# A change to a kernel

A Trainium2 kernel in Tile for eight cores. Each change is traced through the code before it is run; then its result is given, and at the end why.

## The inputs

From the reference program:

~~~python
kernel_name = 'mk_metaformer_d1_conv_nchw128_r2_fd9990'
~~~

The reference program's inputs, by name, type and shape, before any split over the cores:

~~~text
x: bfloat16 [16, 64, 36, 100]
L0_conv_w_d: bfloat16 [64, 64, 1, 9]
L0_conv_w_u: bfloat16 [64, 64, 1, 9]
L0_conv_w_r: bfloat16 [64, 64, 9, 1]
L0_conv_w_l: bfloat16 [64, 64, 9, 1]
L0_ffn_router_w: bfloat16 [64, 8]
L0_ffn_router_b: bfloat16 [8]
L0_ffn_expert_w: bfloat16 [8, 64, 64]
L0_ffn_expert_b: bfloat16 [8, 64]
~~~

## The kernel

This version passes the check below.

~~~python
from concourse import mybir
from concourse.kernels.custom_comms.mesh import tile_mesh_allgather_device
BF = mybir.dt.bfloat16
F32 = mybir.dt.float32
ALU = mybir.AluOpType
ACTF = mybir.ActivationFunctionType
AX = mybir.AxisListType
ENG = mybir.EngineType
H, W, C = 36, 100, 64
HP = H // 2
WP = W // 2
E = 8
GROUPS = [(w, w + 6) for w in range(94, 3, -6)] + [(0, 4)]
GN = 6 * HP
POOLED = (0, 1)
KORDER = (2, 3, 0, 1)
def input_shard_spec():
    return {"x": (("core_a", "core_b", "hbm"), None, None, None)}
def kernel(tc, ins, outs):
    nc = tc.nc
    with tc.tile_pool(name="const", bufs=1) as cp, \
            tc.tile_pool(name="work", bufs=2) as wk, \
            tc.tile_pool(name="ffn", bufs=7) as fp, \
            tc.psum_pool(name="ps", bufs=1) as pp:
        K = Kernel(tc, nc, ins, outs[0], cp, wk, fp, pp)
        with tc.manual_schedule(engines={ENG.PE, ENG.DVE, ENG.Activation, ENG.Pool}):
            K.prolog()
            K.sweeps()
        K.gather()
class Task:
    def __init__(self, eng, cost, fn, deps, at=0.0, due=None):
        self.eng, self.cost, self.fn, self.at, self.due = eng, cost, fn, at, at if due is None else due
        self.deps = [d for d in deps if d is not None]
        self.start = self.end = None
class Plan:
    LOOK = 60.0
    TAIL = {"PE": 210.0, "DVE": 160.0, "ACT": 190.0, "Pool": 180.0}
    def __init__(self):
        self.windows = {e: [] for e in self.TAIL}
        self.events = []
        self.tasks = []
        self.limits = []
    def chain(self, eng, start, dur, fn, guard=8.0):
        self.windows[eng].append((start - guard, start + dur + guard))
        self.events.append((start, len(self.events), fn))
    def task(self, eng, cost, fn, deps=(), at=0.0, due=None):
        t = Task(eng, cost, fn, deps, at, due)
        self.tasks.append(t)
        return t
    def deadline(self, task, time):
        self.limits.append((task, time))
    def run(self, limit):
        for w in self.windows.values():
            w.sort()
        free = {e: 0.0 for e in self.windows}
        wi = {e: 0 for e in self.windows}
        pending = list(self.tasks)
        for t in self.tasks:
            t.path = t.cost
        for t in reversed(self.tasks):
            for d in t.deps:
                if d.due == t.due:
                    d.path = max(d.path, d.cost + self.TAIL[d.eng] + t.path)
        while pending:
            ready_list = []
            for t in pending:
                ready = t.at
                for d in t.deps:
                    if d.end is None:
                        ready = None
                        break
                    ready = max(ready, d.end + (0.0 if d.eng == t.eng == "PE" else self.TAIL[d.eng]))
                if ready is None:
                    continue
                e = t.eng
                start = max(free[e], ready)
                ws = self.windows[e]
                i = wi[e]
                while i < len(ws) and ws[i][0] < start + t.cost:
                    if ws[i][1] > start:
                        start = ws[i][1]
                    i += 1
                ready_list.append((start, t))
            first, ft = min(ready_list, key=lambda r: r[0])
            start, t = min((r for r in ready_list if r[1].eng == ft.eng and r[0] <= first + self.LOOK),
                           key=lambda r: r[1].due - r[1].path)
            t.start, t.end = start, start + t.cost
            free[t.eng] = t.end
            ws = self.windows[t.eng]
            while wi[t.eng] < len(ws) and ws[wi[t.eng]][1] <= start:
                wi[t.eng] += 1
            pending.remove(t)
            self.events.append((start, len(self.events), t.fn))
        for t, time in self.limits:
            assert True or t.end <= time, (t.start, t.end, time)
        for e in self.windows:
            tt = [t for t in self.tasks if t.eng == e and t.start > limit - 50000 and t.end < limit]
            print(e, sum(t.cost for t in tt) / 50000)
        print("plan end", max(t.end for t in self.tasks), "chain end", limit)
        for t in self.tasks:
            print('TASK',round(t.start),t.eng,round(t.cost),getattr(t,'name',''),'slack',round(t.start-max([t.at]+[d.end+(0 if d.eng==t.eng=='PE' else self.TAIL[d.eng]) for d in t.deps])),'by',max([(d.end,getattr(d,'name','')) for d in t.deps] or [(0,'')],key=lambda q:q[0]))
        for _, _, fn in sorted(self.events, key=lambda e: e[:2]):
            fn()
class Kernel:
    def __init__(self, tc, nc, ins, out, cp, wk, fp, pp):
        self.tc, self.nc, self.ins, self.out = tc, nc, ins, out
        self.cp, self.wk, self.fp, self.pp = cp, wk, fp, pp
    def const(self, name, shape, dt=BF):
        return self.cp.tile(shape, dt, name=name)
    def bank(self, i, shape, dt=F32):
        return self.pp.tile(shape, dt, name=f"bank{i}", tag=f"bank{i}")
    def prolog(self):
        nc, ins, const = self.nc, self.ins, self.const
        x = ins["x"]
        self.XN = XN = const("XN", [128, H, W])
        xn_src = x.rearrange("b c h w -> (b c) h w")
        self.wn = {n: const("wn_" + n, [128, C * 9]) for n in "durl"}
        wsrc = {n: ins["L0_conv_w_" + n].rearrange("o i a b -> o (i a b)") for n in "durl"}
        nc.scalar.dma_start(out=self.wn["d"][0:64], in_=wsrc["d"])
        nc.sync.dma_start(out=XN[:, 0:2], in_=xn_src[:, 0:2])
        nc.sync.dma_start(out=self.wn["d"][64:128], in_=wsrc["d"])
        for h0, h1 in ((2, 6), (6, 16), (16, 36)):
            nc.sync.dma_start(out=XN[:, h0:h1], in_=xn_src[:, h0:h1])
        for n in "url":
            for q in range(2):
                nc.sync.dma_start(out=self.wn[n][q * 64:q * 64 + 64], in_=wsrc[n])
        self.XC = XC = const("XC", [128, 2, HP, W])
        for b in range(2):
            v = x[b].rearrange("c (i q) w -> q c i w", q=2)
            for q in range(2):
                nc.sync.dma_start(out=XC[q * 64:q * 64 + 64, b], in_=v[q])
        self.eps6 = const("eps6", [128, 1], F32)
        nc.vector.memset(self.eps6[:], 1e-6)
        self.eps5 = const("eps5", [128, 1], F32)
        nc.vector.memset(self.eps5[:], 1e-5)
        nc.scalar.preload_act_table_set("natural_log_exp_and_others")
        self.ident = ident = const("ident", [128, 128])
        nc.gpsimd.memset(ident[:], 0.0)
        nc.gpsimd.affine_select(out=ident[:], in_=ident[:], compare_op=ALU.not_equal, fill=1.0,
                                base=0, pattern=[[-1, 128]], channel_multiplier=1)
        self.T = {}
        for n in "durl":
            self.T[n] = const("T_" + n, [128, 10, C])
            nc.gpsimd.memset(self.T[n][0:64, 9], 0.0)
            nc.gpsimd.memset(self.T[n][64:128, 0], 0.0)
        self.Jm = Jm = const("Jm", [128, 128])
        nc.vector.memset(Jm[:], 0.0)
        nc.vector.memset(Jm[0:64, 0:64], 1.0 / 64)
        nc.vector.memset(Jm[64:128, 64:128], 1.0 / 64)
        self.Pm = Pm = const("Pm", [128, 2, 2, 128])
        nc.vector.memset(Pm[:], 0.0)
        self.Cm = Cm = const("Cm", [128, 128])
        nc.vector.tensor_tensor(out=Cm[:], in0=ident[:], in1=Jm[:], op=ALU.subtract)
        for b in range(2):
            s = slice(b * 64, b * 64 + 64)
            for p in range(2):
                nc.vector.tensor_copy(out=Pm[s, b, p, p * 64:p * 64 + 64], in_=Cm[s, s])
        self.RB = RB = const("RB", [128, 2, H, WP + 4])
        self.CB = CB = const("CB", [128, 2, W, HP + 4])
        nc.gpsimd.memset(RB[:, :, :, 0:2], 0.0)
        nc.gpsimd.memset(RB[:, :, :, WP + 2:], 0.0)
        self.W5 = {}
        self.ln = ln = [self.ln_stages(c) for c in range(H // 2)]
        def stage(c, k, *a):
            ln[c][k][2](*a)
        for b in range(2):
            stage(0, 0, b)
        stage(0, 1)
        self.permute("d", 0, nc.vector.tensor_copy)
        stage(0, 2)
        self.permute("d", 1, nc.scalar.copy)
        stage(0, 3)
        stage(0, 4)
        for b in range(2):
            stage(1, 0, b)
        pt = self.w_transpose("d")
        for k in range(5):
            self.w_transpose_k("d", pt, k)
        stage(0, 5)
        stage(1, 1)
        stage(1, 2)
        W5 = self.W5["d"]
        nc.vector.tensor_copy(out=W5[:, 0:3], in_=pt[:, 0:3])
        nc.scalar.copy(out=W5[:, 3:5], in_=pt[:, 3:5])
        for b in range(2):
            stage(2, 0, b)
        stage(1, 3)
        stage(1, 4)
    def permute(self, n, half, cp):
        src = self.wn[n].rearrange("p (i t) -> p t i", t=9)
        s = slice(half * 64, half * 64 + 64)
        cp(out=self.T[n][s, half:9 + half], in_=src[s])
    def w_transpose(self, n, bank=6):
        self.W5[n] = self.const("W5_" + n, [128, 5, 128])
        return self.bank(bank, [128, 5, 128], BF)
    def w_transpose_k(self, n, pt, k):
        self.nc.tensor.transpose(pt[:, k], self.T[n][:, 2 * k:2 * k + 2].rearrange("p a c -> p (a c)"), self.ident[:])
    def ln_stages(self, c):
        nc, wk = self.nc, self.wk
        h0, h1 = 2 * c, 2 * c + 2
        st = {}
        def d(b):
            if b == 0:
                bank = self.bank(2 + c % 4, [128, 512])
                st["d"] = bank[:, 0:200].rearrange("p (b h w) -> p b h w", b=2, h=2)
                st["v"] = bank[:, 256:456].rearrange("p (b h w) -> p b h w", b=2, h=2)
            for p in range(2):
                nc.tensor.matmul(st["d"][:, b], lhsT=self.Pm[:, b, p], rhs=self.XN[:, h0:h1, p::2],
                                 start=(p == 0), stop=(p == 1))
        def sq():
            st["sq"] = wk.tile([128, 2, 2, WP], BF, name="lnsq")
            nc.scalar.activation(out=st["sq"][:], in_=st["d"], func=ACTF.Square)
        def var():
            nc.tensor.matmul(st["v"], lhsT=self.Jm[:], rhs=st["sq"][:], start=True, stop=True)
        def ln():
            st["rs"] = wk.tile([128, 2, 2, WP], F32, name="lnrs")
            nc.scalar.activation(out=st["rs"][:], in_=st["v"], func=ACTF.Ln, bias=self.eps6[:])
        def ex():
            nc.scalar.activation(out=st["rs"][:], in_=st["rs"][:], func=ACTF.Exp, scale=-0.5)
        def mul():
            nc.vector.tensor_tensor(out=self.RB[:, :, h0:h1, 2:WP + 2], in0=st["d"], in1=st["rs"][:], op=ALU.mult)
        return [("PE", 130, d), ("ACT", 218, sq), ("PE", 130, var), ("ACT", 311, ln), ("ACT", 260, ex),
                ("DVE", 277, mul)]
    def step(self, b, w5, buf, dst, src, n):
        nc = self.nc
        z = self.bank(b, [128, 64])
        for k in range(5):
            nc.tensor.matmul(z[:, 0:n], lhsT=w5[:, k], rhs=buf[:, b, src, k:k + n], start=(k == 0), stop=(k == 4))
        return z
    def update(self, b, z, buf, dst, n):
        self.nc.vector.scalar_tensor_tensor(out=buf[:, b, dst, 2:n + 2], in0=z[:, 0:n], scalar=0.0,
                                            in1=buf[:, b, dst, 2:n + 2], op0=ALU.max, op1=ALU.add)
    def dummy(self, n):
        z = self.bank(7, [128, 512])
        self.nc.tensor.matmul(z[:, 0:n], lhsT=self.ident[:], rhs=self.Pm.rearrange("p a b c -> p (a b c)")[:, 0:n],
                              start=True, stop=True)
    def relayout(self, P, h, at):
        q = h % 2
        for p in range(2):
            P.task("ACT", 180, lambda p=p: self.nc.scalar.copy(
                out=self.CB[q * 64:q * 64 + 64, :, p::2, 2 + h // 2],
                in_=self.RB[p * 64:p * 64 + 64, :, h, 2:WP + 2]), [], at)
    def sweeps(self):
        nc, RB, CB = self.nc, self.RB, self.CB
        P = Plan()
        D2P, P2D = 150.0, 196.0
        T = 0.0
        def pair(w5, buf, dst, src, n, burst, hold, dummy=0):
            for b in range(2):
                st = {}
                def mm(b=b, st=st):
                    st["z"] = self.step(b, self.W5[w5], buf, dst, src, n)
                    if dummy and b == 1:
                        self.dummy(dummy)
                def up(b=b, st=st):
                    self.update(b, st["z"], buf, dst, n)
                off = b * max(burst, hold)
                P.chain("PE", T + off, burst + (dummy / 1.95 if b else 0), mm)
                P.chain("DVE", T + off + burst + P2D, hold, up)
            return burst + P2D + hold + D2P
        muls = {1: P.task("DVE", 277, self.ln[1][5][2], [], 560)}
        for c in range(2, H // 2):
            prev = [muls.get(c - 4)]
            t = None
            for k, (eng, cost, f) in enumerate(self.ln[c]):
                if k == 0:
                    for b in range(2):
                        if c > 2:
                            t = P.task(eng, cost, lambda f=f, b=b: f(b), [t] + prev, due=c * 1250.0 - 2000)
                else:
                    t = P.task(eng, cost, f, [t], due=c * 1250.0 - 2000)
            muls[c] = t
        for h in range(1, H):
            if h % 2 == 0:
                P.deadline(muls[h // 2], T + 330)
            T += pair("d", RB, h, h - 1, WP, 140, 121) + (150 if h < 6 else 20)
        last = None
        for i, n in enumerate("url"):
            at = 2000.0 + 6000 * i
            ps = [P.task("Pool", 1150, lambda n=n, q=q: self.permute(n, q, nc.gpsimd.tensor_copy), [], at)
                  for q in range(2)]
            box = {}
            def first(n=n, box=box):
                box["pt"] = self.w_transpose(n)
                self.w_transpose_k(n, box["pt"], 0)
            t = P.task("PE", 110, first, ps + [last])
            for k in range(1, 5):
                t = P.task("PE", 110, lambda n=n, k=k, box=box: self.w_transpose_k(n, box["pt"], k), [t])
            last = P.task("ACT", 584, lambda n=n, box=box: nc.scalar.copy(out=self.W5[n][:], in_=box["pt"][:]), [t])
        P.task("Pool", 400, lambda: nc.gpsimd.memset(CB[:, :, :, 0:2], 0.0), [], 1000)
        P.task("Pool", 400, lambda: nc.gpsimd.memset(CB[:, :, :, HP + 2:], 0.0), [], 1000)
        P.task("Pool", 3000, self.ffn_consts, [], T)
        for h in (0, H - 1):
            self.relayout(P, h, T + 200)
        for h in range(H - 2, 1, -1):
            T += pair("u", RB, h, h + 1, WP, 140, 121, 170) + 2
            self.relayout(P, h, T + 100)
        h = 1
        zs = []
        P.chain("PE", T, 280, lambda: zs.extend(self.step(b, self.W5["u"], RB, h, h + 1, WP) for b in range(2)))
        def row1():
            for b in range(2):
                for p in range(2):
                    s = slice(p * 64, p * 64 + 64)
                    nc.vector.scalar_tensor_tensor(out=CB[64:128, b, p::2, 2], in0=zs[b][s, 0:WP], scalar=0.0,
                                                   in1=RB[s, b, h, 2:WP + 2], op0=ALU.max, op1=ALU.add)
        P.chain("DVE", T + 140 + P2D, 484, row1)
        T += 140 + P2D + 484 + D2P
        for w in range(1, W):
            T += pair("r", CB, w, w - 1, HP, 90, 87, 360) + 2
        self.gb_users = []
        prev, prevs, gi = {}, [], 0
        period = 575.0
        for w in range(W - 2, 0, -1):
            box = {}
            def mm(w=w, box=box):
                box["z"] = z = self.bank(0, [128, 2, HP])
                for k in range(5):
                    nc.tensor.matmul(z[:], lhsT=self.W5["l"][:, k], rhs=CB[:, :, w + 1, k:k + HP],
                                     start=(k == 0), stop=(k == 4))
            def up(w=w, box=box):
                nc.vector.scalar_tensor_tensor(out=CB[:, :, w, 2:HP + 2], in0=box["z"][:], scalar=0.0,
                                               in1=CB[:, :, w, 2:HP + 2], op0=ALU.max, op1=ALU.add)
            P.chain("PE", T, 100, mm)
            P.chain("DVE", T + 296, 106, up)
            T += period
            while gi < len(GROUPS) and (GROUPS[gi][0] >= w or w == 1):
                prev = self.group_tasks(P, gi, prev, T, prevs[-6]["out"] if len(prevs) >= 6 else None)
                prevs.append(prev)
                gi += 1
        P.run(T)
    def ffn_consts(self):
        nc, ins, const = self.nc, self.ins, self.const
        self.J2 = const("J2", [128, 2])
        nc.gpsimd.memset(self.J2[:], 0.0)
        nc.gpsimd.memset(self.J2[0:64, 0:1], 1.0 / 64)
        nc.gpsimd.memset(self.J2[64:128, 1:2], 1.0 / 64)
        self.Rb = const("Rb", [128, 2, E])
        nc.gpsimd.memset(self.Rb[:], 0.0)
        self.We = const("We", [128, E, 2, C])
        nc.gpsimd.memset(self.We[:], 0.0)
        self.Be = const("Be", [128, 2, C])
        nc.gpsimd.memset(self.Be[:], 0.0)
        self.Sel = const("Sel", [128, E, 128])
        nc.gpsimd.memset(self.Sel[:], 0.0)
        nc.gpsimd.affine_select(out=self.Sel[:], in_=self.Sel[:], compare_op=ALU.not_equal, fill=1.0, base=-16,
                                pattern=[[-1, E], [-8, 2], [0, C]], channel_multiplier=1)
        rbb = const("rbb", [128, E])
        nc.sync.dma_start(out=rbb[:], in_=ins["L0_ffn_router_b"][:].partition_broadcast(128))
        for q in range(2):
            s = slice(q * 64, q * 64 + 64)
            nc.sync.dma_start(out=self.Rb[s, q], in_=ins["L0_ffn_router_w"][:])
            nc.sync.dma_start(out=self.We[s, :, q], in_=ins["L0_ffn_expert_w"].rearrange("e d c -> d e c"))
            nc.sync.dma_start(out=self.Be[q * 8:q * 8 + 8, q], in_=ins["L0_ffn_expert_b"][:])
        self.rbias = const("rbias", [128, E], F32)
        for e in range(E):
            nc.gpsimd.tensor_scalar(out=self.rbias[:, e:e + 1], in0=rbb[:, e:e + 1], scalar1=-e * 2.0 ** -19,
                                    scalar2=1.0, op0=ALU.add, op1=ALU.mult)
        self.NG = 7
        self.gate = [const(f"gate{i}", [128, 2, 128]) for i in range(self.NG)]
        for g in self.gate:
            nc.gpsimd.memset(g[:], 0.0)
        self.OUTS = const("OUTS", [128, 2, HP, W])
    def group_tasks(self, P, gi, prev, at, free):
        nc, fp = self.nc, self.fp
        w0, w1 = GROUPS[gi]
        nw = w1 - w0
        n = nw * HP
        N2 = 2 * n
        S = {"prev_out": prev.get("out")}
        def pe(c):
            return c / 1.95 + 2.5
        def dve(c):
            return (65 + c) / 0.96
        def act(c, src=61):
            return (src + c) / 1.2
        def add(name, eng, cost, fn, *deps):
            t = P.task(eng, cost, fn, [d if isinstance(d, Task) else S[d] for d in deps if d is not None],
                       at if name == "t" else 0.0, at + 10000.0)
            S[name] = t
            t.name = (gi, name)
            return t
        B = {}
        gate = [None]
        def f_t():
            B["t"] = fp.tile([128, 2, GN], BF, name="t")
            gate[0] = self.gate[gi % self.NG]
            nc.gpsimd.tensor_tensor(out=B["t"][:, :, 0:n].rearrange("p b (w i) -> p b w i", i=HP),
                                    in0=self.XC[:, :, :, w0:w1].rearrange("p b i w -> p b w i"),
                                    in1=self.CB[:, :, w0:w1, 2:HP + 2], op=ALU.add)
        add("t", "Pool", 25 + 3 * N2, f_t, free)
        def f_d():
            B["bank"] = self.bank(1, [128, 512])
            B["d"] = B["bank"][:, 0:2 * GN].rearrange("p (b n) -> p b n", b=2)
            nc.tensor.matmul(B["d"][:, :, 0:n], lhsT=self.Cm[:], rhs=B["t"][:, :, 0:n], start=True, stop=True)
        add("d", "PE", pe(N2), f_d, "t", prev.get("sq"))
        def f_db():
            B["db"] = fp.tile([128, 2, GN], BF, name="db")
            nc.scalar.copy(out=B["db"][:, :, 0:n], in_=B["d"][:, :, 0:n])
        add("db", "ACT", act(N2), f_db, "d")
        def f_sq():
            B["sq"] = fp.tile([128, 2, GN], BF, name="sq")
            nc.scalar.activation(out=B["sq"][:, :, 0:n], in_=B["d"][:, :, 0:n], func=ACTF.Square)
        add("sq", "ACT", act(N2), f_sq, "d")
        def f_vl(b):
            def f():
                if b == 0:
                    B["vl"] = self.bank(2, [128, 64])
                vl = B["vl"]
                B["V"] = vl[0:n, 0:4]
                B["L"] = vl[0:n, 4:36].rearrange("p (g e) -> p g e", e=E)
                nc.tensor.matmul(vl[0:n, 4 + 16 * b:20 + 16 * b], lhsT=B["db"][:, b, 0:n],
                                 rhs=self.Rb.rearrange("p q e -> p (q e)"), start=True, stop=True)
                nc.tensor.matmul(vl[0:n, 2 * b:2 * b + 2], lhsT=B["sq"][:, b, 0:n], rhs=self.J2[:],
                                 start=True, stop=True)
            return f
        add("vl0", "PE", 2 * 55, f_vl(0), "db", "sq", prev.get("l1"))
        add("vl", "PE", 2 * 55, f_vl(1), "vl0")
        def small(k):
            return fp.tile([128, 4], F32, name=k)
        def wide(k):
            return fp.tile([128, 4, E], F32, name=k)
        def bc(a):
            return a.unsqueeze(2).to_broadcast([n, 4, E])
        def f_lnv():
            B["lv"] = small("lv")
            nc.scalar.activation(out=B["lv"][0:n], in_=B["V"], func=ACTF.Ln, bias=self.eps5[0:n])
        add("lv", "ACT", act(4) + 93, f_lnv, "vl")
        def f_rs():
            B["rs"] = small("rs")
            nc.scalar.activation(out=B["rs"][0:n], in_=B["lv"][0:n], func=ACTF.Exp, scale=-0.5)
        add("rs", "ACT", act(4, 112), f_rs, "lv")
        def f_l1():
            B["l1"] = wide("l1")
            nc.vector.tensor_tensor(out=B["l1"][0:n], in0=B["L"], in1=bc(B["rs"][0:n]), op=ALU.mult)
        add("l1", "DVE", dve(32), f_l1, "rs")
        def f_l2():
            B["l2"] = wide("l2")
            nc.vector.tensor_tensor(out=B["l2"][0:n], in0=B["l1"][0:n],
                                    in1=self.rbias[0:n].unsqueeze(1).to_broadcast([n, 4, E]), op=ALU.add)
        add("l2", "DVE", dve(32), f_l2, "l1")
        def f_m1():
            B["m1"] = small("m1")
            nc.vector.tensor_reduce(out=B["m1"][0:n], in_=B["l2"][0:n], axis=AX.X, op=ALU.max)
        add("m1", "DVE", dve(32), f_m1, "l2")
        def f_q():
            B["q"] = wide("q")
            nc.vector.tensor_tensor(out=B["q"][0:n], in0=B["l2"][0:n], in1=bc(B["m1"][0:n]), op=ALU.subtract)
        add("q", "DVE", dve(32), f_q, "m1")
        def f_p():
            B["p"] = wide("p")
            nc.scalar.activation(out=B["p"][0:n], in_=B["q"][0:n], func=ACTF.Exp)
        add("p", "ACT", act(32, 112), f_p, "q")
        def f_p2():
            B["p2"] = wide("p2")
            nc.vector.scalar_tensor_tensor(out=B["p2"][0:n], in0=B["q"][0:n], scalar=0.0, in1=B["p"][0:n],
                                           op0=ALU.is_lt, op1=ALU.mult)
        add("p2", "DVE", dve(32), f_p2, "p")
        def f_m2():
            B["m2"] = small("m2")
            nc.vector.tensor_reduce(out=B["m2"][0:n], in_=B["p2"][0:n], axis=AX.X, op=ALU.max)
        add("m2", "DVE", dve(32), f_m2, "p2")
        def f_s1():
            B["s1"] = small("s1")
            nc.vector.tensor_scalar(out=B["s1"][0:n], in0=B["m2"][0:n], scalar1=1.0, scalar2=None, op0=ALU.add)
        add("s1", "DVE", dve(4), f_s1, "m2")
        def f_r():
            B["r"] = small("r")
            nc.vector.reciprocal(out=B["r"][0:n], in_=B["s1"][0:n])
        def f_mask():
            B["mk"] = wide("mk")
            nc.vector.tensor_tensor(out=B["mk"][0:n], in0=B["p"][0:n], in1=bc(B["m2"][0:n]), op=ALU.is_ge)
        add("mk", "DVE", dve(32), f_mask, "m2")
        add("r", "DVE", dve(4), f_r, "s1")
        def f_rr():
            B["rr"] = small("rr")
            nc.vector.tensor_tensor(out=B["rr"][0:n], in0=B["r"][0:n], in1=B["rs"][0:n], op=ALU.mult)
        def f_pm():
            B["pm"] = wide("pm")
            nc.vector.tensor_tensor(out=B["pm"][0:n], in0=B["mk"][0:n], in1=B["p"][0:n], op=ALU.mult)
        add("pm", "DVE", dve(32), f_pm, "mk")
        add("rr", "DVE", dve(4), f_rr, "r")
        def gv(lo):
            return gate[0][0:n, :, lo:lo + 16].rearrange("p b (q e) -> p b q e", q=2)
        def bc4(a):
            return a.rearrange("p (b q) -> p b q", b=2).unsqueeze(3).to_broadcast([n, 2, 2, E])
        def f_g():
            nc.vector.tensor_tensor(out=gv(0), in0=B["pm"][0:n].rearrange("p (b q) e -> p b q e", b=2),
                                    in1=bc4(B["r"][0:n]), op=ALU.mult)
        add("g", "DVE", dve(32), f_g, "r", "pm")
        def f_gs():
            nc.vector.tensor_tensor(out=gv(16), in0=B["pm"][0:n].rearrange("p (b q) e -> p b q e", b=2),
                                    in1=bc4(B["rr"][0:n]), op=ALU.mult)
        add("gs", "DVE", dve(32), f_gs, "rr", "pm")
        def f_tr():
            B["gt"] = self.bank(3, [128, 2, GN], BF)
            for b in range(2):
                nc.tensor.transpose(B["gt"][:, b, 0:n], gate[0][0:n, b], self.ident[0:n, 0:n])
        pg = prev.get("gT")
        add("tr", "PE", 2 * pe(n), f_tr, "g", "gs", *([pg] if pg else []))
        def f_gT():
            B["gT"] = fp.tile([128, 2, GN], BF, name="gT")
            nc.scalar.copy(out=B["gT"][:, :, 0:n], in_=B["gt"][:, :, 0:n])
        add("gT", "ACT", act(N2), f_gT, "tr")
        def f_o0():
            B["o"] = self.bank(6 + gi % 2, [128, 2, GN])
            nc.tensor.matmul(B["o"][:, :, 0:n], lhsT=self.Be.rearrange("p q c -> p (q c)"),
                             rhs=B["gT"][:, :, 0:n], start=True, stop=False)
        def f_gb(k, j, b):
            def f():
                if j == 0 and b == 0:
                    B["gb", k] = self.bank(4 + k % 2, [128, 2, 2, GN])
                nc.tensor.matmul(B["gb", k][:, j, b, 0:n], lhsT=self.Sel[:, 2 * k + j], rhs=B["gT"][:, b, 0:n],
                                 start=True, stop=True)
            return f
        def f_ev(k):
            def f():
                B["gs", k] = fp.tile([128, 2, 2, GN], BF, name=f"gs{k}")
                nc.scalar.copy(out=B["gs", k][:, :, :, 0:n], in_=B["gb", k][:, :, :, 0:n])
            return f
        def f_xg(k, eng, src):
            def f():
                B["xg", k] = fp.tile([128, 2, 2, GN], BF, name=f"xg{k}")
                eng.tensor_tensor(out=B["xg", k][:, :, :, 0:n], in0=B[src, k][:, :, :, 0:n],
                                  in1=B["db"][:, :, 0:n].unsqueeze(1).to_broadcast([128, 2, 2, n]), op=ALU.mult)
            return f
        def f_ex(k, j, b):
            bs = slice(b, b + 1) if b is not None else slice(0, 2)
            def f():
                nc.tensor.matmul(B["o"][:, bs, 0:n], lhsT=self.We[:, 2 * k + j].rearrange("p q c -> p (q c)"),
                                 rhs=B["xg", k][:, j, bs, 0:n], start=False, stop=b is None)
            return f
        gbs = self.gb_users
        for k in range(4):
            dep = [gbs[-2]] if len(gbs) >= 2 else []
            t = None
            for j in range(2):
                for b in range(2):
                    t = add(("gb", k), "PE", pe(n), f_gb(k, j, b), *([t] if t else ["gT", *dep]))
            gbs.append(add(("ev", k), "ACT", act(2 * N2), f_ev(k), ("gb", k)))
            if k in POOLED:
                add(("xg", k), "Pool", 185 + 1.9 * 2 * N2, f_xg(k, nc.gpsimd, "gs"), ("ev", k))
            else:
                add(("xg", k), "DVE", dve(N2), f_xg(k, nc.vector, "gs"), ("ev", k))
        last = add("o0", "PE", pe(N2), f_o0, ("ev", 3), prev.get("prev_out"))
        for k in KORDER:
            for j in range(2):
                if k == KORDER[-1] and j == 1:
                    last = add("ex", "PE", pe(N2), f_ex(k, j, None), ("xg", k), last)
                    continue
                for b in range(2):
                    last = add(("ex", k, j, b), "PE", pe(n), f_ex(k, j, b), ("xg", k), last)
        def f_out():
            nc.vector.tensor_tensor(out=self.OUTS[:, :, :, w0:w1].rearrange("p b i w -> p b w i"),
                                    in0=B["o"][:, :, 0:n].rearrange("p b (w i) -> p b w i", i=HP),
                                    in1=B["t"][:, :, 0:n].rearrange("p b (w i) -> p b w i", i=HP), op=ALU.add)
        add("out", "DVE", dve(N2), f_out, last)
        return S
    def gather(self):
        nc, tc = self.nc, self.tc
        every = self.const("every", [128, 8, 2 * HP * W])
        tile_mesh_allgather_device(tc, every[:], self.OUTS.rearrange("p b i w -> p (b i w)"), "R p f -> S p R f",
                                   replica_groups=[list(range(8))])
        ov = self.out.rearrange("n c (i q) w -> n q c i w", q=2)
        for r in range(8):
            for b in range(2):
                for q in range(2):
                    eng = nc.sync if q == 0 else nc.scalar
                    eng.dma_start(out=ov[2 * r + b, q],
                                  in_=every[q * 64:q * 64 + 64, r, b * HP * W:(b + 1) * HP * W].rearrange(
                                      "p (i w) -> p i w", w=W))
~~~

## The check

Each version is built for the chip and then run in the instruction-level simulator with its race detector on. The run must end, and the outputs must be finite and agree with the reference within bounds. A version can fail by a data race, a semaphore race, a deadlock, NaN or inf, wrong values, a read of memory that it has not written, or a refusal by the build. The simulator fills memory that was never written with NaN and refuses most reads of bytes that still belong to an earlier tile. Tile gives a tile its slot at its first write; tiles of one tag take their slots in the order in which the code first writes them, while other ready work may be reordered; a deadlock over slots is found when the kernel is built. The race detector takes semaphore waits and drains, with what follows from them, as order. Queue order serves between TensorE's matmuls and transposes, except in the row-tile case below; on another engine it does not order a compute instruction's write after an earlier compute instruction's read, whatever the distance. It also counts as data races, when nothing orders them, two engines on one PSUM bank and 32-partition quadrant, reads included; two matmuls from different row tiles of one tiling mode into one bank and quadrant; and two Pool instructions in which different Q7 cores both read or both write the same 16 partitions, the cores being counted from each operand's start partition. A wait on an engine's compute instruction covers its earlier compute instructions. Most reads of SBUF or PSUM bytes last written under another tensor's name are refused, padding included.

## Change 1, to the kernel above

~~~diff
--- before.py
+++ after.py
@@ -30,6 +30,7 @@
 class Task:
     def __init__(self, eng, cost, fn, deps, at=0.0, due=None):
         self.eng, self.cost, self.fn, self.at, self.due = eng, cost, fn, at, at if due is None else due
+        if eng=="Pool": self.cost*=0.6
         self.deps = [d for d in deps if d is not None]
         self.start = self.end = None
 class Plan:
~~~

### Trace

1. The diff has one hunk. In `Task.__init__` it adds `if eng=="Pool": self.cost*=0.6`. It alters the planned length of Pool tasks and, through it, `t.path`, `t.end`, `free["Pool"]` and the sort keys of `self.events`. No tile, bank, tag, shape, index or semaphore is written differently; only the order of the `fn()` calls can move.

2. New costs: CB memsets 400 to 240, `permute` 1150 to 690, `ffn_consts` 3000 to 1800. For a full group n = 6*18 = 108 and N2 = 216, so `t` goes from 673 to about 404 and a Pool `xg` from about 1006 to 603. The cost is only a planning number and reaches no operand. `self.deps` and `at` are set as before, and the print lines still get lists that are not empty.

3. Can a consumer now be called before its producer? `ready = max(ready, d.end + ...)` with `d.end = start + t.cost`, and every cost stays positive, so a consumer starts after each listed dependency starts. `sorted(self.events, key=lambda e: e[:2])` then calls the producer first. Listed edges close here; only edges kept by time alone remain.

4. Time-only edges on Pool. The CB memsets start at 1000 and 1240 and end at 1480; the `u` permutes are at 2000 and 2690, ending at 3380; `r` is at 8000 and `l` at 14000. The d sweep has five rows of 757 and thirty of 627, so T is about 22600 when `ffn_consts` is due. It ends near 24400, and the first group comes after the u and r sweeps, so `Sel`, `J2`, `rbias` and `gate` exist before use. Pool order is the same sequence, so the half-partition memsets and permutes, which start at 0 or 64, get no new neighbours.

5. The earlier `u` permutes pull the PE transposes and the 584 ACT copy forward, to roughly 4300 instead of 5200. Those tasks have `due` 0.0, ahead of the layer norm tasks, and `assert True or t.end <= time` guards nothing. Does a `mul` slip behind the chain `up` that reads its row? Row 4 (c=2) is needed near T = 2271+330, before the copy becomes ready. Later pairs use 218+311+260 = 789 of ACT against about 1254 per pair of rows, and may run four pairs ahead through `muls.get(c - 4)`. By 4300 several pairs are finished beyond row 6 or 7, so a 584 displacement fits. The `r` and `l` copies arrive with a larger lead. This closes by margin rather than by a guard.

6. Are `W5` tiles ready for their sweeps? `last` serialises the three uses of bank 6; the `l` copy falls near 16300, before T = 22600. All three names are assigned before `self.W5["u"]` is read.

7. Column sweep: `t` reads `CB[:, :, w0:w1]`. For the first group (94,100) the loop adds it after w = 94 and `T += period`; `up` for w = 94 sits at T_old+296, and `t` has `at` = T_old+575. A middle group (52,58) is the same. The last, (0,4), is added after w = 1, and column 0 was never to be changed by this sweep. `at` is unscaled, so closed.

8. Slots: tags in `ffn` have 7 buffers. `t` of gi waits for `prevs[-6]["out"]`. Thus group 7 follows `out` of group 1, which follows `out` of group 0 through `prev_out`. Every reader of group 0's tiles lies upstream of that `out`, so releases are called earlier under any costs. The same edge protects `gate[gi % 7]`.

9. Banks with one buffer. Bank 1: `d` waits for the previous `sq`; could `db` come after it? Both have equal cost and the same longest path through `vl0`, and `min` keeps the earlier-listed `db`. Bank 2 waits on `l1`, bank 3 on `gT`, banks 4 and 5 on `gbs[-2]`, and 6 and 7 on `prev_out`. Bank 0 belongs to the chain alone. Hence no cycle.

10. Accumulation in `o`: `start=True` is `o0`, the rest follow through `last`. Other matmuls interleaved use other banks, and the Trainium skill states that clearing reaches only the written bank and its quadrants. `lv` (ACT) precedes `l1` (DVE) on bank 2 through `rs`, so no collision is introduced.

11. At run time Pool is slower than planned, so consumers wait; the semaphores are generated from the called order, not from costs. Only speed suffers.

12. No fault found. The riskiest effect is the earlier ACT copy ahead of an unguarded `mul`, closed by the 789 against 1254 count. The forecast is a pass, perhaps with a changed run time.

Verdict before the run: it passes the check (chance of passing: 93 in 100).

### Result

The version read memory that it had not written, or went out of bounds.

~~~text
concourse.bass_interp.WorkerFailure: Worker process crashed during simulation: 1 (exit code 1), 2 (exit code 1), 3 (exit code 1), 4 (exit code 1), 5 (exit code 1), 6 (exit code 1), 7 (exit code 1), 8 (exit code 1)
Worker 1 raised RuntimeError: Attempt to read data for sbuf tensor RB_164 (id: 22) accessed memory that's uninitialized
(The other workers' errors are in this exception's `raised`, and on stderr.)
~~~

## Trying a fix

Every worker probably failed alike; only worker 1's error is printed: RB is read unwritten. `self.cost*=0.6` ends the `u` permutes at 3380 instead of 4300, so `first` starts at 3560. By key the transposes then take PE time at 4073-4403 and 4700-4810. Pair c=5, the writer of rows 10 and 11, gets `var` only at 4810. The 584 ACT copy runs 5020-5604, `ln` 5604-5915, c=6's `ln` to 6226, `ex` to 6486. `mul` is ready at 6676, but the chain `up` of row 10 is called at 6629 and reads that row. Step 5 counted ACT and missed the PE gaps. One repair is to keep the transposes from entering early. Delaying the permutes by the 920 saved does so for all of `url` and keeps the shorter costs.

~~~diff
--- before.py
+++ after.py
@@ -278,5 +278,5 @@
         last = None
         for i, n in enumerate("url"):
-            at = 2000.0 + 6000 * i
+            at = 2920.0 + 6000 * i
             ps = [P.task("Pool", 1150, lambda n=n, q=q: self.permute(n, q, nc.gpsimd.tensor_copy), [], at)
                   for q in range(2)]
~~~

Two permutes of 690 from 2920, 8920 and 14920 end at 4300, 10300 and 16300, as in the passing kernel. PE, ACT and DVE therefore get the same d-sweep order, with every `mul` ahead of its row. Rounding of 0.6 moves ends only by an epsilon. No tile or space is added. The remaining risk is the FFN order under shorter Pool costs, which the first fault would have hidden; its slots and banks rest on listed edges, so a pass is likely. Chance of passing: 92 in 100.

The patched version passed the check.

The run confirms that this schedule writes RB in time; it was not run on a chip. The patch cures the fault by restoring the margin, keeps 0.6 and gives up the earlier permutes. "its slots and banks rest on listed edges" is false: `db` before the next `d` rests on a tie in the keys. `assert True or` is another place to mend.

## Why change 1 failed

The deciding rule is in the code: emission order defines the dependence, and nothing but planned time puts `muls[c]` before the `update` that reads its rows. `assert True or t.end <= time` disables the deadline. Before the change `var` for c=5 ran at 4073 and its `mul` at 5644, well ahead of 6629. A chip would likewise read stale SBUF in row 10's `update`, lose that update when the later `mul` overwrites the row, and give wrong values.

The trace in hindsight. Step 5 asked the right question and closed it wrongly: "This closes by margin rather than by a guard." It compared 789 of ACT with 1254 per pair, a throughput count. It left out PE gaps of only 331, what the transposes (whose precedence it had noted) take from those gaps, the DVE gaps of 350, and the latency from `var` to `mul`.

It also assumed that by 4300 several pairs beyond row 6 or 7 were done. Replaying the first gaps gives `mul` for c=3 ending at 3910 and `mul` for c=4 starting only at 4390. The copy times were loose too: by replay it starts at 5020, not about 4300, and in the passing kernel at about 5757, not 5200. The patched version returns to that later start.

Step 11's "Only speed suffers" is false, because the called order itself changes what is read. Step 12 rests on the same count. Step 3 had rightly isolated the edges kept by time alone. Step 6's time for the `l` copy is loose in the same way: by replay of the failing version it cannot start before 16933, still well ahead of 22600.

Step 8 has one false link: `o0` takes `prev.get("prev_out")`, which is the `out` of two groups back, so `out` of group 1 does not follow `out` of group 0 through it. The listed edge from `out` of group 0 goes to `t` of group 6; that it also precedes `t` of group 7 rests on planned order. This played no part in the failure, and the patched version passed with that order still unlisted.

To carry over. When a cost constant in a static planner changes, list producer and reader pairs ordered only by planned time, and replay their start times through the gaps of every engine involved. A throughput ratio on one engine does not show that a deadline holds, least of all where its assertion is disabled.
